# A change to a kernel

A Trainium2 kernel in raw Bass. Each change is traced through the code before it is run; then its result is given, and at the end why.

## The inputs

The reference program's inputs, by name, type and shape:

~~~text
x: float32 [12500, 64]
src: int32 [400000]
dst: int32 [400000]
edge_attr_64: float32 [400000, 64]
edge_type_8: int32 [400000]
node_type_4: int32 [12500]
L0_gnn_W1: float32 [128, 64]
L0_gnn_b1: float32 [64]
L0_gnn_W2: float32 [64, 64]
L0_gnn_b2: float32 [64]
L1_gnn_u: float32 [128, 64]
L1_gnn_W1: float32 [192, 64]
L1_gnn_b1: float32 [64]
L1_gnn_W2: float32 [64, 64]
L1_gnn_b2: float32 [64]
L2_gnn_W_gc: float32 [64, 3]
L2_gnn_b_gc: float32 [1, 3]
L2_gnn_W_lin: float32 [64, 64]
L2_gnn_b_lin: float32 [64]
L3_gnn_Wk: float32 [4, 64, 64]
L3_gnn_Wq: float32 [4, 64, 64]
L3_gnn_Wv: float32 [4, 64, 64]
L3_gnn_Wa: float32 [4, 64, 64]
L3_gnn_rel_att: float32 [4, 8, 16, 16]
L3_gnn_rel_msg: float32 [4, 8, 16, 16]
L3_gnn_rel_pri: float32 [4, 8]
~~~

## The kernel

This version passes the check below. Parts that the changes do not touch are left out, as marked.

~~~python
from contextlib import ExitStack
import concourse.bass as bass
from concourse import mybir
P = 128
SUB = 5
KS = 5
COLS = SUB * KS
F = 64
NB = 7
H, HD, ET, NTY = 4, 16, 8, 4
HR = HD + 1
ROW3 = H * (HR + 1)
AGW = F + 1
KEY = F + 2
PER = 6
GRP, CHUNK = 5, 125
# ... lines 17 to 26 left out
AX = mybir.AxisListType.X
def spread(ap, n):
    return ap.unsqueeze(len(ap.shape)).broadcast_to([*ap.shape, n])
# ... lines 30 to 33 left out
class Link:
    def __init__(self, eng, sem, base):
        self.eng, self.sem, self.base, self.n = eng, sem, base, 0
    def __call__(self, ins):
        ins.then_inc(self.sem, 1)
        self.n += 1
        self.eng.wait_ge(self.sem, self.base + self.n)
def gnn_program(nc, x, src, dst, attr, etype, ntype, w, out):
# ... lines 42 to 47 left out
    NT = -(-N // P)
    NP = NT * P
    NBAT = NT // NB
# ... lines 51 to 64 left out
    tab_t = scratch("tab_t", (NP * ET, 2 * F))
# ... lines 66 to 70 left out
    with ExitStack() as ctx, ExitStack() as ctx_a, ExitStack() as ctx_e, ExitStack() as ctx_b, ExitStack() as ctx_p, ExitStack() as ctx_0, ExitStack() as ctx_1, ExitStack() as ctx_2:
        def sb(name, shape, dt=F32, stack=ctx):
            return stack.enter_context(nc.sbuf_tensor(name, shape, dt))
        def sem(name):
            return ctx.enter_context(nc.semaphore(name))
        pair = [ctx.enter_context(nc.psum_tensor(f"pair{i}", [P, 1024], F32)) for i in range(2)]
        bank = [ctx.enter_context(nc.psum_tensor(f"bank{i}", [P, 512], F32)) for i in range(4)]
# ... lines 78 to 83 left out
        ident = sb("ident", [P, P])
# ... lines 85 to 111 left out
        b1_0 = sb("b1_0", [P, F])
        b2_0 = sb("b2_0", [P, F])
        w2_0 = sb("w2_0", [P, 2, F])
        w1_1 = sb("w1_1", [P, F])
        w1u_1 = sb("w1u_1", [F, F])
        u_col = sb("u_col", [F, 1])
# ... lines 118 to 124 stand in the diff
        w_a3 = sb("w_a3", [F, NTY, F])
        w_rel = sb("w_rel", [P, ET, F])
        pri = sb("pri", [F, H, ET])
        cnt = sb("cnt", [P, NT])
        lo_of = sb("lo_of", [P, NPAIR])
        pair_i = sb("pair_i", [1, 2, NPAIR], I32)
# ... lines 131 to 163 left out
        rat = sb("rat", [F, ET, F], F32, A)
# ... lines 165 to 189 left out
        sm = sb("sm", [P, 8, NB])
# ... lines 191 to 206 left out
        ya = [sb(f"ya{i}", [P, NB, F]) for i in range(3)]
        yb = [sb(f"yb{i}", [P, NB, F]) for i in range(3)]
        sq = sb("sq", [P, NB, F])
        cT = sb("cT", [P, NB, P])
# ... lines 211 to 221 left out
        xmT = [sb(f"xmT{i}", [P, NTY // 2, P], F32, N2) for i in range(2)]
        kvT = [sb(f"kvT{i}", [P, P], F32, N2) for i in range(2)]
        trow = [sb(f"trow{i}", [P, ET, 2 * F], F32, N2) for i in range(2)]
        N2.close()
        sel = sb("sel", [P, NB, NTY, F])
        src_in = sem("sources_in")
        ids_in, w_in, x_in, oob_in = sem("ids_in"), sem("w_in"), sem("x_in"), sem("joins_in")
        pre, prep_m, wprep2, prep_x = sem("pre"), sem("prep_m"), sem("wprep2"), sem("parts_done")
        cst_c = sem("cst_c")
        cst_p, cst_v, zeroed, prep, wprep = sem("cst_p"), sem("cst_v"), sem("zeroed"), sem("prep"), sem("wprep")
        e0_z = sem("starts_zeroed")
        l_st, l_tr, l_ev, l_mm, l_a, l_b, l_ao = [sem("l_" + n) for n in
                                                 ("staged", "tr", "ev", "mm", "a", "b", "a_out")]
        l_out = [sem(f"l_b_out{i}") for i in range(2)]
        a_st, a_col, a_cnt, a_sum, a_base, a_init, a_oh, a_od, a_pos, a_prod, a_adv, a_red, a_idx, a_hist, a_pre, a_done = [
            sem("a_" + n) for n in ("staged", "key_column", "counted", "totals", "base", "start", "onehot", "onehot_dst",
                                    "ranks", "prod", "advance", "hist_step", "index", "hist", "prefix", "indices")]
        a_tab, a_end, a_ctm = sem("a_pair_tables"), sem("a_ends"), sem("a_count_sums")
        a_ld = [sem(f"a_ld{i}") for i in range(2)]
        a_sc = [sem(f"a_scat{i}") for i in range(2)]
        p_ld = [sem(f"p_block{i}") for i in range(PER)]
        p_oh, p_mm, p_ac, p_zero = [sem("p_" + n) for n in ("onehot", "sums", "added", "zeroed")]
        fr, fr_w, scat = sem("first_rows_in"), sem("first_rows_out"), sem("starts_scattered")
        b_p1, b_a, b_s, b_u, b_tr, b_h, b_msg, b_st = [
            sem("b_" + n) for n in ("open", "side", "run", "sum", "tr", "relu", "msg", "staged")]
        c_t1, c_s, c_st = sem("c_keep"), sem("c_run"), sem("c_staged")
        d_q, d_pr, d_ar, d_mp, d_m, d_dm, d_ex, d_wm, d_ta, d_acc, d_st = [
            sem("d_" + n) for n in ("side", "prod", "score", "open", "max", "diff", "exp", "wmsg",
                                    "decay", "acc", "staged")]
        g_in = [sem(f"gat_in{i}") for i in range(KS)]
        e_in = [sem(f"side_in{i}") for i in range(2)]
        r_out = [sem(f"run_out{i}") for i in range(2)]
        k_tl, k_tr, k_ev, k_fu, k_tb, k_row, k_in, k_fix, k_sc = [
            sem("k_" + n) for n in ("tails", "tr", "ev", "full", "trback", "rows", "heads_in", "heads_out", "scan")]
        prv = sem("before_in")
        n_r = [sem(f"n_rows{b}") for b in range(NBAT)]
# ... lines 258 to 272 stand in the diff
        def sides(n, t, tp):
            return 16 * n * tiles_of(tp) + t * 8 + (16 if tp == 0 else 8)
        def gathered(eng, n, t, k):
            eng.wait_ge(g_in[k], (n * T + t) * (16 * SUB) + 16 * SUB)
        def scattered(eng, t, tp):
# ... lines 278 to 295 left out
        def with_products(eng, body, products):
# ... lines 297 to 299 left out
            for first, last, more in ((2, NBAT - 1, True), (NBAT, T - 2, False)):
                with loop(eng, first, last, 2) as t:
# ... lines 302 to 314 left out
        late = [(rat[h * HD:(h + 1) * HD, :, h * HD:(h + 1) * HD], w["L3_rel_att_T"][h]) for h in range(H)]
        loads = late + [
            (w_ab[:, 0, :], W1[0:F, :]), (w_ab[:, 1, :], W1[F:2 * F, :]),
            (w2_0[0:F, 0, :], W2), (w2_0[F:P, 1, :], W2),
            (b1_0[:], wide(w["L0_gnn_b1"])), (b2_0[:], wide(w["L0_gnn_b2"])),
# ... lines 320 to 326 stand in the diff
            for i, n in enumerate(("k", "v", "q")):
                loads.append((w_kvq[ty % 2 * F:ty % 2 * F + F, ty // 2, i * F:(i + 1) * F], w[f"L3_gnn_W{n}"][ty]))
            loads.append((w_a3[:, ty, :], w["L3_gnn_Wa"][ty]))
        for h in range(H):
            loads.append((w_rel[F + h * HD:F + (h + 1) * HD, :, h * HD:(h + 1) * HD],
# ... lines 332 to 337 left out
        def _(sp):
# ... lines 339 to 342 left out
            sp.wait_ge(zeroed, ZR)
# ... lines 344 to 438 left out
                             ).then_inc(n_out[c], 16)
            with loop(sp, 0, NBAT) as b:
                table_out("1", b, tab_x2)
            edge_io("c", None, c_s, run2, F, False)
            t_rows = tab_t.rearrange("(t p e) f -> p t (e f)", p=P, e=ET)
# ... lines 444 to 450 stand in the diff
                        b = b0 + j // NB
                        sp.wait_ge(tq, b + 1)
                        sp.dma_start(node_tiles(tab_q)[:, bass.ds(b * NB, NB), :], side[:, bass.ds(b * NB, NB), :]
                                     ).then_inc(n_out["2"], 16)
            sp.wait_ge(scat, 2 * 16 * NT)
# ... lines 456 to 465 left out
        def _(pool):
            pool.memset(ident[:], 0.0).then_inc(cst_p, 1)
# ... lines 468 to 472 left out
            pool.affine_select(out=ident[:], in_=ident[:], compare_op=ALU.not_equal, fill=1.0, base=0,
# ... lines 474 to 488 left out
            def scatter(t, tp, first):
                pool.wait_ge(a_ld[tp], t * (8 * SUB) + (16 * SUB if tp == 0 else 8 * SUB))
                pool.wait_ge(a_col, t + 1)
                pool.nop(nofuse=True)
                for k in range(KS):
                    pool.wait_ge(a_idx, t * KS + (k + 1))
                    pool.nop(nofuse=True)
# ... lines 496 to 520 left out
            def gathers(c, table, width, staged, per, used):
                def body(t, tp, first):
                    pool.wait_ge(staged, (t + 1) * per)
                    pool.nop(nofuse=True)
                    for k in range(KS):
# ... lines 526 to 529 left out
                        if not first:
                            pool.wait_ge(used, t * KS + (k - 1 if c == "c" else k - KS + 1))
                            pool.nop(nofuse=True)
# ... lines 533 to 558 left out
            for b in range(NBAT):
                pool.wait_ge(tq, b + 1)
# ... lines 561 to 563 left out
            for i in range(2):
                pool.wait_ge(t_o[i], 16 + 8 * NT)
# ... lines 566 to 568 left out
        def _(act):
            act.wait_ge(zeroed, ZR)
            def stage_x(b):
                act.activation(xst[:], x_sb[:, bass.ds(b * NB, NB), :], ACT.Copy).then_inc(l_st, 1)
            def products(b, i):
                act.wait_ge(l_tr, b + 1)
                stage_x(b + 1)
                act.activation(xTs[i][:, 0:4, :], pair[0][0:F, 0:512].rearrange("p (c n) -> p c n", c=4),
                               ACT.Copy).then_inc(l_ev, 1)
                act.activation(xTs[i][:, 4:NB, :], pair[0][0:F, 512:512 + (NB - 4) * P]
                               .rearrange("p (c n) -> p c n", n=P), ACT.Copy).then_inc(l_ev, 1)
                act.wait_ge(l_mm, b + 1)
                act.wait_ge(l_out[i], b * 8 + (16 if i == 0 else 8))
                act.activation(bst[i][:], pair[1][:, 0:NB * P].rearrange("p (c n) -> p c n", n=P)[:, :, F:2 * F],
                               ACT.Copy).then_inc(l_b, 1)
            def stage_a(t, tp):
                cs = bass.ds(t * KS, KS)
                act.activation(st_sh[tp][:], s_hb[:, :, cs], ACT.Copy).then_inc(a_st, 1)
                act.activation(st_dh[tp][:], d_hi[:, :, cs], ACT.Copy).then_inc(a_st, 1)
                act.activation(st_dl[tp][:], d_lo[:, :, cs], ACT.Copy).then_inc(a_st, 1)
            def key_column(t, tp):
                act.activation(at[tp][:, :, :, AGW], src_i[:, :, bass.ds(t * KS, KS)], ACT.Copy).then_inc(a_col, 1)
# ... lines 591 to 606 left out
            def stage(c, st, index, t, tp, with_pen):
                cs = bass.ds(t * KS, KS)
                act.activation(gi[tp][:], index[:, :, cs], ACT.Copy).then_inc(st, 1)
                if not with_pen:
                    act.activation(ct[tp][:], cont[:, :, cs], ACT.Copy).then_inc(st, 1)
                else:
                    act.activation(pn[tp][:], cont[:, :, cs], ACT.Copy, bias=-FAR, scale=FAR).then_inc(st, 1)
            act.wait_ge(a_done, 1)
            stage("b", b_st, src_i, 0, 0, True)
            def phase_b(t, tp, first):
                for k in range(KS):
# ... lines 618 to 622 left out
                    act.activation(hT[q][:, 0:2, :], bank[q][:, 0:256].rearrange("p (c n) -> p c n", c=2),
                                   ACT.Relu).then_inc(b_h, 1)
                    act.activation(hT[q][0:F, 2, :], bank[q][0:F, 256:384], ACT.Relu).then_inc(b_h, 1)
# ... lines 626 to 630 left out
            def root(c, n, lane):
                act.wait_ge(n_s[c], n + 1)
                act.activation(sm[:, lane + 2, :], sm[:, lane + 1, :], ACT.Sqrt, bias=eps_c[:, 0:1], scale=1.0 / F
                               ).then_inc(n_rt[c], 1)
            def node_columns(c, m):
                for i, n, source in ((0, 4, 0), (4, NB - 4, 512)):
                    act.activation(cT[0:m, i:i + n, :], pair[0][0:m, source:source + n * P].rearrange(
                        "p (c n) -> p c n", c=n), ACT.Copy).then_inc(n_ev[c], 1)
            def hidden1(b):
                act.wait_ge(n_m["1"], hidden_made(b))
                for i, n, source in ((0, 4, 0), (4, NB - 4, 512)):
                    act.activation(hTn[0:F, i:i + n, :], pair[1][0:F, source:source + n * P].rearrange(
                        "p (c n) -> p c n", c=n), ACT.Relu, bias=c_1[:, 0:1]).then_inc(n_ev["1"], 1)
            def columns1(b):
                act.wait_ge(n_m["1"], columns_made(b))
                node_columns("1", P)
            def update1(b):
                act.wait_ge(n_m["1"], update_made(b))
                if b >= 3:
                    act.wait_ge(n_use["1"], b - 2)
                act.activation(yb[b % 3][:], bank[0][:, 0:NB * F].rearrange("p (c f) -> p c f", c=NB), ACT.Relu
                               ).then_inc(n_ev["1"], 1)
# ... lines 653 to 666 left out
            act.wait_ge(n_use["1"], NBAT)
            stage("c", c_st, src_i, 0, 0, False)
            def phase_c(t, tp, first):
                if not first:
                    act.wait_ge(c_s, t * KS)
                stage("c", c_st, src_i, t + 1, 1 - tp, False)
# ... lines 673 to 694 stand in the diff
            evac_xm(0)
            evac_kv(0)
            for n in range(NT):
# ... lines 698 to 709 stand in the diff
                for k in range(KS):
                    n = t * KS + k
                    q = (tp + k) % 2
                    act.wait_ge(d_dm, n * 2 + 2)
                    if not (first and k < 2):
# ... lines 715 to 726 left out
            def columns3(b):
                act.wait_ge(n_m["3"], b * 2 + 1)
                for i, n in ((0, 4), (4, NB - 4)):
                    act.activation(cT[0:F, i:i + n, :], bank[i // 4][0:F, 0:n * P].rearrange("p (c n) -> p c n", c=n),
                                   ACT.Copy).then_inc(n_ev["3"], 1)
# ... lines 732 to 737 left out
        def _(pe):
            def transposes(dst_pair, source, m):
                pe.nop(nofuse=True)
                for i in range(NB):
                    last = pe.transpose(dst_pair[0:m, i * P:(i + 1) * P], source[:, i, 0:m], ident[:])
                return last
            pe.wait_ge(cst_v, 3)
            pe.wait_ge(pre, 5)
            def weights():
                pe.wait_ge(wprep, 2)
                for e in range(ET):
                    last = pe.matmul(bank[0][0:F, e * F:(e + 1) * F], rat[:, e, :], rat[:, e, :], start=True, stop=True)
                last.then_inc(prep_m, 1)
                pe.matmul(bank[1][0:F, 0:1], w1u_1[:], u_col[:], start=True, stop=True).then_inc(prep_m, 1)
                pe.wait_ge(wprep, 3)
                for o in range(0, NC, 512):
                    n = min(512, NC - o)
                    last = pe.matmul(pair[0][:, o:o + n], ones[0:1, :], joins[0:1, 0, o:o + n], start=True, stop=True)
                last.then_inc(prep_m, 1)
                pe.wait_ge(wprep, 5)
            def x_products(b, i):
                pe.wait_ge(l_ev, b * 2 + 2)
                pe.wait_ge(l_a, b + 1)
                for c in range(NB):
                    last = pe.matmul(pair[1][:, c * P:(c + 1) * P], xTs[i][:, c, :],
                                     w_ab[:].rearrange("p a f -> p (a f)"), start=True, stop=True)
                last.then_inc(l_mm, 1)
            def products(b, i):
# ... lines 766 to 768 left out
                transposes(pair[0], xst, F).then_inc(l_tr, 1)
                x_products(b, i)
            hist = bank[2][:, 0:NT]
            pe.matmul(hist, zero_bf[:], zero_bf[:, 0:NT], start=True, stop=False, skip_group_check=True)
            acc = bank[3][:, 0:SUB * NT]
            flat = lambda v: v.rearrange("p s h -> p (s h)")
            for s in range(SUB):
                counts = bank[1][0:GRP * HIS, s * (GRP * LOS):(s + 1) * (GRP * LOS)]
                for c in range(CL // CHUNK):
                    n = s * (CL // CHUNK) + c
                    pe.wait_ge(a_cnt, 2 * n + 2)
                    for g in range(0, CHUNK, GRP):
                        last = pe.matmul(counts, of_hi[n % 2][:, g:g + GRP, :].rearrange("p c h -> p (c h)"),
                                         of_lo[n % 2][:, g:g + GRP, :].rearrange("p c h -> p (c h)"),
                                         start=c == 0 and g == 0, stop=c == CL // CHUNK - 1 and g == CHUNK - GRP)
                    last.then_inc(a_ctm, 1)
            pe.wait_ge(a_cnt, 2 * SUB * (CL // CHUNK) + 1)
            pe.matmul(bank[0][:, 0:SUB * NT].rearrange("p (s h) -> p s h", s=SUB), ones[0:GRP * HIS, :],
# ... lines 787 to 790 left out
            def phase_a(t, tp, first):
                for k in range(KS):
# ... lines 793 to 797 left out
                    for s in range(SUB):
                        last = pe.matmul(hist, oh_lo[q][:, s, :], oh_hi[q][:, s, :], start=False, stop=False,
                                         skip_group_check=True)
                    last.then_inc(a_red, 1)
# ... lines 802 to 808 left out
            pe.matmul(bank[0][:, 0:NT], upper[:], deg[:], start=True, stop=True)
            pe.matmul(bank[1][:, 0:NT], ones[:], deg[:], start=True, stop=True).then_inc(a_hist, 1)
            pe.wait_ge(a_end, 1)
            pe.transpose(bank[2][0:NT, 0:P], ends[:, 3, :], ident[:]).then_inc(a_hist, 1)
            pe.wait_ge(a_end, 2)
            for o in range(0, NPAIR, 512):
                n = min(512, NPAIR - o)
                last = pe.matmul(pair[0][:, o:o + n], ones[0:NT, :], past[:, o:o + n], start=True, stop=True)
            last.then_inc(a_hist, 1)
            pe.wait_ge(a_done, 1)
            def rows_T(t, tp, k, early):
# ... lines 820 to 824 left out
                pe.nop(nofuse=True)
                for i in range(2):
                    pe.transpose(bank[q][:, i * P:(i + 1) * P],
                                 ub[q][:, 2 * i:2 * i + 2, :].rearrange("p s f -> p (s f)"), ident[:])
                pe.transpose(bank[q][0:F, 2 * P:3 * P], ub[q][:, 4, :], ident[:]).then_inc(b_tr, 1)
            def messages(t, tp, k, early):
# ... lines 831 to 835 left out
                o = bank[2 + q]
# ... lines 837 to 841 left out
            def bucket_sums(j, i, early):
# ... lines 843 to 845 left out
                for s in range(SUB):
                    last = pe.matmul(pair[i % 2][:, 0:AGW], ohb[i % 2][:, s, :], blk[i][:, s, 0:AGW],
                                     start=(s == 0), stop=(s == SUB - 1))
                last.then_inc(p_mm, 1)
# ... lines 850 to 860 left out
            def carry(n, width, parts):
                pe.wait_ge(k_tl, n + 1)
                for j in range(parts):
                    for s in range(SUB):
                        last = pe.transpose(pair[j][0:width, s * P:(s + 1) * P], tails[:, s, j, 0:width], ident[:])
                last.then_inc(k_tr, 1)
                pe.wait_ge(k_fu, n + 1)
                for j in range(parts):
                    into = carT[0:width, j, 0:NC].rearrange("w (p s) -> w s p", s=SUB)
                    for s in range(SUB):
                        last = pe.transpose(bank[j][:, s * width:(s + 1) * width], into[:, s, :],
                                            ident[0:width, 0:width])
                last.then_inc(k_tb, 1)
            carry(0, F, 1)
            def columns1(b):
                pe.wait_ge(n_v["1"], b + 1)
                transposes(pair[0], comb[b % 3], 2 * F).then_inc(n_m["1"], 1)
            columns1(0)
            for b in range(NBAT):
                pe.wait_ge(n_ev["1"], columns_done(b))
                for i, n in ((0, 4), (4, NB - 4)):
                    last = pe.matmul(pair[1][0:F, i * P:(i + n) * P], w1_1[:],
                                     cT[:, i:i + n, :].rearrange("p c n -> p (c n)"), start=True, stop=True)
                last.then_inc(n_m["1"], 1)
                if b + 1 < NBAT:
                    columns1(b + 1)
                pe.wait_ge(n_ev["1"], hidden_done(b))
                for i in range(NB):
                    last = pe.matmul(bank[0][:, i * F:(i + 1) * F], hTn[:, i, :], w2_1[:], start=True, stop=True)
                last.then_inc(n_m["1"], 1)
            carry(1, F, 1)
            def columns2(b):
# ... lines 893 to 914 stand in the diff
                pe.wait_ge(ta1, n + 1)
# ... lines 916 to 936 stand in the diff
                products2(b)
            xm_T(0)
            project(0)
            for n in range(NT):
                b, j = n // NB, n % NB
                if n + 1 < NT:
                    xm_T(n + 1)
                typed_rows(n)
# ... lines 945 to 953 stand in the diff
                pe.wait_ge(n_v["3"], b + 1)
                pe.nop(nofuse=True)
                for i in range(NB):
                    last = pe.transpose(bank[i // 4][0:F, i % 4 * P:(i % 4 + 1) * P], ya[b % 3][:, i, :], ident[:])
                last.then_inc(n_m["3"], 1)
                pe.wait_ge(n_ev["3"], b * 2 + 2)
                if b:
                    pe.wait_ge(tv, NBAT + b)
                for i in range(NB):
                    o = pair[1][:, i * 256:(i + 1) * 256] if i < 4 else pair[0][:, (i - 4) * 256:(i - 3) * 256]
                    last = pe.matmul(o, cT[0:F, i, :], w_a3[:].rearrange("p a f -> p (a f)"),
                                     start=True, stop=True)
                last.then_inc(n_m["3"], 1)
        @block.vector
        def _(v):
            TT = v.tensor_tensor
            TS = v.tensor_scalar
            tokens = iter(range(20))
            def token():
                i = next(tokens)
                return v.memset(marks[:, i:i + 1], 0.0)
            v.memset(zeros[:], 0.0).then_inc(zeroed, 1)
# ... lines 976 to 981 stand in the diff
            v.memset(cont[:, :, 0:1], 0.0).then_inc(zeroed, 1)
            v.memset(nt_i[:], 0).then_inc(zeroed, 1)
# ... lines 984 to 990 stand in the diff
                v.memset(at[i][:, :, :, F:F + 1], 1.0).then_inc(pre, 1)
            v.memset(zero_bf[:], 0.0).then_inc(pre, 1)
            v.memset(eps_c[:], LN_EPS).then_inc(pre, 1)
            v.memset(nmask[:, :, NT:NT + 1], 0.0).then_inc(pre, 1)
            v.memset(before_i[:, 0:1], -1).then_inc(zeroed, 1)
# ... lines 996 to 998 left out
            v.tensor_copy(idn_bf[:], ident[:]).then_inc(cst_v, 1)
# ... lines 1000 to 1002 left out
            link(TS(lo_bf[:], upper[:], -1.0, 1.0, ALU.mult, ALU.add))
            v.wait_ge(zeroed, ZR)
            v.wait_ge(src_in, 16)
            def part(parts, ids_, *ops):
                link(TS(part_i[:], ids_[:, :, 0:CL], *ops))
# ... lines 1008 to 1013 left out
            for s in range(SUB):
                for c in range(CL // CHUNK):
# ... lines 1016 to 1018 left out
                    TT(of_hi[n % 2][:], spread_mid(iota_bf[:, 0:HIS], CHUNK), spread(d_hi[:, s, cols_], HIS), ALU.is_equal
                       ).then_inc(a_cnt, 1)
                    TT(of_lo[n % 2][:], spread_mid(iota_bf[:, 0:LOS], CHUNK), spread(d_lo[:, s, cols_], LOS), ALU.is_equal
# ... lines 1022 to 1024 left out
            for s in range(SUB):
                link(TT(joint[:, s], bank[1][0:GRP * HIS, s * (GRP * LOS):(s + 1) * (GRP * LOS)]
                        .rearrange("p (c l) -> p c l", c=GRP), spread(own_c[:], LOS), ALU.mult))
            link(v.tensor_reduce(by_lo[:], joint[:].rearrange("p s c l -> p s l c"), AX, ALU.add))
            for s in range(SUB):
                link(TT(by_h[:, s].rearrange("p (h l) -> p h l", h=HIS), spread_mid(by_lo[:, s], HIS), spread(own_h[:], LOS),
                        ALU.mult))
            token().then_inc(a_cnt, 1)
# ... lines 1033 to 1035 left out
            link(v.tensor_copy(cntp[:], bank[0][:, 0:SUB * NT].rearrange("p (s h) -> p s h", s=SUB)))
            link(v.tensor_reduce(ends[:, 0, :], cntp[:].rearrange("p s h -> p h s"), AX, ALU.add))
            v.tensor_tensor_scan(ends[:, 1, :], ones[:, 0:NT], ends[:, 0, :], 0.0, ALU.mult, ALU.add).then_inc(ch_pre, 1)
# ... lines 1039 to 1043 left out
            token().then_inc(a_base, 1)
            link(TS(part_i[:], dst_i[:], 127, None, ALU.bitwise_and))
            v.tensor_copy(d_lo[:, :, 0:CL], part_i[:]).then_inc(prep, 1)
            def heads_of_chains():
# ... lines 1048 to 1050 left out
                link(TT(same[:], dst_i[:], spread(first_i[:], CL), ALU.is_equal))
                link(v.tensor_reduce(head_n[:], same[:], AX, ALU.add))
# ... lines 1053 to 1056 left out
                link(TS(apart[:], apart[:], SKIP, None, ALU.mult))
                link(TT(joined_x[:], head_x[:], apart[:], ALU.add))
                link(v.scalar_tensor_tensor(t_idx[:, :, 0:CL], src_i[:, :, 0:CL], float(ET), t_idx[:, :, 0:CL],
                                            ALU.mult, ALU.add))
            def weights():
# ... lines 1062 to 1066 left out
                link(TS(pri[:], pri[:], 1.0 / float(HD) ** 0.5, None, ALU.mult))
                v.wait_ge(x_in, 64)
                for ty in range(NTY):
                    TS(nmask[:, ty, 0:NT], nt_i[:], float(ty), None, ALU.is_equal).then_inc(wprep2, 1)
                token().then_inc(wprep, 2)
# ... lines 1072 to 1074 left out
                link(TT(joins[0:1, 0, :], joins[0:1, 0, :], joins[0:1, 1, :], ALU.mult))
                token().then_inc(wprep, 1)
                v.wait_ge(prep_m, 3)
                TT(w_rel[0:F, :, 0:F].rearrange("p e (h d) -> p e h d", h=H),
                   bank[0][0:F, :].rearrange("p (e h d) -> p e h d", e=ET, h=H),
                   spread(pri[:].rearrange("p h e -> p e h"), HD), ALU.mult).then_inc(wprep, 1)
                TT(c_1[:], bank[1][0:F, 0:1], b1_1[:], ALU.add).then_inc(wprep2, 1)
                link(v.tensor_copy(fj[:], pair[0][:, 0:NC]))
                TS(fjp[:], fj[:], 1.0, FAR, ALU.subtract, ALU.mult).then_inc(wprep, 1)
            def side_rows(b, i):
# ... lines 1085 to 1087 left out
                TT(side[:, bass.ds(b * NB, NB), :],
                   pair[1][:, 0:NB * P].rearrange("p (c n) -> p c n", n=P)[:, :, 0:F],
# ... lines 1090 to 1104 left out
            def positions(t, tp, k, first):
# ... lines 1106 to 1113 left out
                with nc.allow_low_precision(reason="one whole number of each row is not zero"):
                    v.tensor_reduce(ag_idx[tp][:, k, :], prod[q][:], AX, ALU.add).then_inc(a_idx, 1)
# ... lines 1116 to 1126 left out
            v.tensor_copy(deg[:], bank[2][:, 0:NT]).then_inc(a_pre, 1)
# ... lines 1128 to 1130 left out
            v.tensor_tensor_scan(W(1), ones[:, 0:NT], W(0), 0.0, ALU.mult, ALU.add).then_inc(ch_pre, 1)
# ... lines 1132 to 1152 left out
            TS(past[:], jj[0:NT, :], endT[:, 0:1], None, ALU.is_gt).then_inc(a_end, 1)
# ... lines 1154 to 1157 left out
            TS(pair_i[0:1, 1, :], pair[0][0:1, 0:NPAIR], float(NT - 1), None, ALU.min).then_inc(a_tab, 1)
# ... lines 1159 to 1168 left out
            token().then_inc(a_done, 1)
            def cols(a, b):
                return a[:, b * NB:(b + 1) * NB]
            def x_rows(b):
                return x_sb[:, b * NB:(b + 1) * NB, :]
# ... lines 1174 to 1183 left out
            def open_max(t, tp, k, first):
                TT(p1[:], previous(tp, k, F, first), spread(pn[tp][:, :, k], F), ALU.add).then_inc(b_p1, 1)
# ... lines 1186 to 1197 left out
            def open_bucket(t, i, first):
# ... lines 1199 to 1202 left out
                v.scalar_tensor_tensor(ohb[i % 2][:], spread_mid(iota_bf[:], SUB), lo_of[:, bass.ds(j, 1)],
                                       spread(blk[i][:, :, AGW], P), ALU.add, ALU.is_equal).then_inc(p_oh, 1)
            def add_bucket(j, i, first):
# ... lines 1206 to 1210 left out
                TT(cnt[:, bass.ds(tile, 1)], cnt[:, bass.ds(tile, 1)], pair[i % 2][:, F:AGW], ALU.add).then_inc(p_ac, 1)
# ... lines 1212 to 1247 left out
            def carry(n, width, parts, run_done):
# ... lines 1249 to 1251 left out
                else:
# ... lines 1253 to 1255 left out
                    v.tensor_copy(o[:, :, 1], spread(r[:, :, :, HR], HR)).then_inc(k_tl, 1)
                v.wait_ge(k_tr, n + 1)
                for j in range(parts):
                    klink(v.tensor_copy(tailT[0:width, j, :].rearrange("w (p s) -> w s p", s=SUB),
                                       pair[j][0:width, 0:NC].rearrange("w (s p) -> w s p", s=SUB)))
# ... lines 1261 to 1267 left out
                elif n == 1:
                    v.tensor_tensor_scan(upto(0), J0, tT(0), 0.0, ALU.mult, ALU.add).then_inc(k_fu, 1)
                else:
# ... lines 1271 to 1276 left out
                    klink(TT(tT(0), tT(0), fT(1), ALU.mult))
                    v.tensor_tensor_scan(upto(0), fT(0), tT(0), 0.0, ALU.mult, ALU.add).then_inc(k_fu, 1)
                v.wait_ge(k_tb, n + 1)
                v.wait_ge(k_in, 16 * SUB * (n + 1))
                if parts == 1:
                    TT(heads[:, :, 0:width], heads[:, :, 0:width],
                       bank[0][:, 0:SUB * width].rearrange("p (s f) -> p s f", s=SUB), ALU.max if n == 0 else ALU.add
                       ).then_inc(k_row, 1)
                else:
                    o = heads[:].rearrange("p s (h d) -> p s h d", h=H)
                    i0, i1 = [bank[j][:, 0:SUB * width].rearrange("p (s h d) -> p s h d", s=SUB, h=H) for j in (0, 1)]
# ... lines 1288 to 1292 left out
                    klink(TT(o[:, :, :, 0:HR], o[:, :, :, 0:HR], spread(hw[:, 1], HR), ALU.mult))
                    klink(TT(kept, i0, spread(hw[:, 2], HR), ALU.mult))
                    TT(o[:, :, :, 0:HR], o[:, :, :, 0:HR], kept, ALU.add).then_inc(k_row, 1)
            def norm(c, link, y, lane, roots, dst):
                mean, var, std, scale = [sm[:, lane + i, :] for i in range(4)]
                link(v.tensor_reduce(mean, y, AX, ALU.add))
                link(TS(mean, mean, -1.0 / F, None, ALU.mult))
                link(TT(y, y, spread(mean, F), ALU.add))
                link(TT(sq[:], y, y, ALU.mult))
                v.tensor_reduce(var, sq[:], AX, ALU.add).then_inc(n_s[c], 1)
                v.wait_ge(n_rt[c], roots)
                link(v.reciprocal(scale, std))
                return TT(dst, y, spread(scale, F), ALU.mult)
# ... lines 1306 to 1315 left out
            link1, link2, link3 = [Link(v, ch_n[c], 0) for c in "123"]
            roots = {c: 0 for c in "123"}
            def root_of(c):
                roots[c] += 1
                return roots[c]
            def gather1(b):
                y, both = ya[b % 3][:], comb[b % 3]
                r = rows_in(b, 0)
                link1(TT(y, r[:, :, 0:F], spread(cols(dmask, b), F), ALU.mult))
                link1(TT(y, y, x_rows(b), ALU.add))
                if b >= 3:
                    v.wait_ge(n_m["1"], columns_made(b - 3))
                link1(norm("1", link1, y, 0, root_of("1"), both[:, :, 0:F]))
                TT(both[:, :, F:2 * F], side[:, b * NB:(b + 1) * NB, :], spread(cols(cnt, b), F), ALU.mult
                   ).then_inc(n_v["1"], 1)
            def update1(b):
                y = yb[b % 3][:]
                v.wait_ge(n_ev["1"], update_done(b))
                link1(TT(y, y, comb[b % 3][:, :, 0:F], ALU.add))
                norm("1", link1, y, 4, root_of("1"), x_rows(b)).then_inc(n_use["1"], 1)
                v.wait_ge(n_use["1"], b + 1)
            klink(TS(cnt[:], cnt[:], 1.0, None, ALU.max))
            klink(v.reciprocal(cnt[:], cnt[:]))
# ... lines 1339 to 1343 left out
            def phase_c(t, tp, first):
                v.wait_ge(c_st, t * 2 + 2)
                v.wait_ge(r_out[tp], sides(1, t, tp))
                for k in range(KS):
# ... lines 1348 to 1350 left out
                    TT(p1[:], previous(tp, k, F, first), spread(ct[tp][:, :, k], F), ALU.mult).then_inc(c_t1, 1)
                    v.wait_ge(c_t1, n + 1)
                    gathered(v, 1, t, k)
                    TT(run_view(tp, F)[:, :, k, :], p1[:], gat[:, k, :, 0:F], ALU.add).then_inc(c_s, 1)
            each_iteration(v, phase_c)
            def gather2(b):
                r = rows_in(b, 1)
# ... lines 1358 to 1365 stand in the diff
                link2(TT(g, o[:, :, F:F + 3], spread_mid(bgc[:], NB), ALU.add))
                link2(TS(g, g, 0.0, None, ALU.max))
# ... lines 1368 to 1377 stand in the diff
                TT(xm[b % 2][:], x_rows(b).unsqueeze(2).broadcast_to([P, NB, NTY, F]),
# ... lines 1379 to 1399 stand in the diff
            def before3(tp, k, first):
                if k:
                    return rows3(tp)[:, :, k - 1]
                return zrow if first else rows3(1 - tp)[:, :, KS - 1]
            def weigh(t, tp, k):
                n, q = t * KS + k, (tp + k) % 2
                v.wait_ge(d_ex, n * 2 + 2)
                TT(wm[q][:, :, :, 0:HD], gat[:, k, :, F:2 * F].rearrange("p s (h d) -> p s h d", h=H),
                   spread(wm[q][:, :, :, HD], HD), ALU.mult).then_inc(d_wm, 1)
            def decay(t, tp, k, first):
# ... lines 1410 to 1412 left out
                TT(ta[:], before3(tp, k, first)[:, :, :, 0:HR], spread(al[q][:], HR), ALU.mult).then_inc(d_ta, 1)
# ... lines 1414 to 1418 left out
            def phase_d(t, tp, first):
# ... lines 1420 to 1422 left out
                for k in range(KS):
# ... lines 1424 to 1428 left out
                    v.nop(nofuse=True)
# ... lines 1430 to 1432 left out
                    TT(pr[:], gat[:, k, :, 0:F], cur[:], ALU.mult).then_inc(d_pr, 1)
# ... lines 1434 to 1439 left out
                    v.tensor_reduce(ar[:], pr[:].rearrange("p s (h d) -> p s h d", h=H), AX, ALU.add
# ... lines 1441 to 1443 left out
                    TT(mp[:], before3(tp, k, first)[:, :, :, HR], spread(pn[tp][:, :, k], H), ALU.add
# ... lines 1445 to 1458 left out
            def gather3(b):
                a = rows_in(b, 2).rearrange("p c (h d) -> p c h d", h=H)
                inv = s4[:, b % 3]
                if b >= 3:
                    v.wait_ge(n_v["3"], b - 2)
                    v.wait_ge(n_m["3"], (b - 3) * 2 + 1)
                link3(v.reciprocal(inv, a[:, :, :, HD]))
                link3(TT(inv, inv, spread(cols(dmask, b), H), ALU.mult))
                TT(ya[b % 3][:].rearrange("p c (h d) -> p c h d", h=H), a[:, :, :, 0:HD], spread(inv, HD), ALU.mult
                   ).then_inc(n_v["3"], 1)
            def update3(b):
                z = yb[b % 3][:]
                v.wait_ge(n_m["3"], b * 2 + 2)
                for c0, n, o in ((0, 4, pair[1]), (4, NB - 4, pair[0])):
                    ins = TT(sel[:, c0:c0 + n], o[:, 0:n * 256].rearrange("p (c a f) -> p c a f", c=n, a=NTY),
                             nmask[:, :, b * NB + c0:b * NB + c0 + n].rearrange("p y t -> p t y").unsqueeze(3)
                             .broadcast_to([P, n, NTY, F]), ALU.mult)
                    if c0 == 0:
                        link3(ins)
                    else:
                        ins.then_inc(tv, 1)
                v.wait_ge(tv, NBAT + b + 1)
                link3(TT(sel[:, :, 0:2], sel[:, :, 0:2], sel[:, :, 2:4], ALU.add))
                link3(TT(z, sel[:, :, 0], x_rows(b), ALU.add))
                link3(TT(z, z, sel[:, :, 1], ALU.add))
                norm("3", link3, z, 4, root_of("3"), x_rows(b)).then_inc(n_use["3"], 1)
# ... lines 1485 to 1488 left out
_WEIGHTS = ["L0_gnn_W1", "L0_gnn_b1", "L0_gnn_W2", "L0_gnn_b2", "L1_gnn_u", "L1_gnn_W1", "L1_gnn_b1",
            "L1_gnn_W2", "L1_gnn_b2", "L2_gnn_W_gc", "L2_gnn_b_gc", "L2_gnn_b_lin", "L3_gnn_Wk", "L3_gnn_Wq",
            "L3_gnn_Wv", "L3_gnn_Wa", "L3_gnn_rel_msg", "L3_gnn_rel_pri"]
def kernel(**inputs):
# ... lines 1493 to 1498 left out
    laid["L2_W_lin_T"] = _np.ascontiguousarray(_np.asarray(inputs["L2_gnn_W_lin"]).T)
# ... lines 1500 to 1509 left out
~~~

## The check

Each version is built for the chip and then run in the instruction-level simulator with its race detector on. The run must end, and the outputs must be finite and agree with the reference within bounds. A version can fail by a data race, a semaphore race, a deadlock, NaN or inf, wrong values, a read of memory that it has not written, or a refusal by the build. The simulator fills memory that was never written with NaN and refuses most reads of bytes that still belong to an earlier tile. The race detector takes semaphore waits and drains, with what follows from them, as order. Queue order serves between TensorE's matmuls and transposes, except in the row-tile case below; on another engine it does not order a compute instruction's write after an earlier compute instruction's read, whatever the distance. It also counts as data races, when nothing orders them, two engines on one PSUM bank and 32-partition quadrant, reads included; two matmuls from different row tiles of one tiling mode into one bank and quadrant; and two Pool instructions in which different Q7 cores both read or both write the same 16 partitions, the cores being counted from each operand's start partition. A wait on an engine's compute instruction covers its earlier compute instructions. Most reads of SBUF or PSUM bytes last written under another tensor's name are refused, padding included.

## Change 1, to the kernel above

~~~diff
--- before.py
+++ after.py
@@ -118,7 +118,7 @@
         b1_1 = sb("b1_1", [F, 1])
         c_1 = sb("c_1", [F, 1])
         w2_1 = sb("w2_1", [F + 1, F])
-        w_2 = sb("w_2", [F, F + 3])
+        w_2 = sb("w_2", [P, 2, F + 3])
         bgc = sb("bgc", [P, 3])
         blin = sb("blin", [P, F])
         w_kvq = sb("w_kvq", [P, NTY // 2, 3 * F])
@@ -258,15 +258,16 @@
         n_use, n_v, n_s, n_rt, n_m, n_ev = [{c: sem(f"n{c}_{n}") for c in "123"} for n in
                                             ("used", "dve", "squares", "root", "pe", "act")]
         n_out = {c: sem(f"n{c}_out") for c in "12"}
-        tp1, tp2, tp4, tq = sem("t_xT"), sem("t_proj"), sem("t_prod"), sem("t_queries")
-        ta1, ta2, ta3, tv = sem("t_xT_sb"), sem("t_kvT_sb"), sem("t_rows"), sem("t_masked")
+        tp1, tp2, tp3, tp4, tq = sem("t_xT"), sem("t_proj"), sem("t_query_mm"), sem("t_prod"), sem("t_queries")
+        ta1, ta2, ta3, tv = sem("t_xT_sb"), sem("t_kvT_sb"), sem("t_key_rows"), sem("t_masked")
+        tv3 = sem("t_value_rows")
         t_o = [sem(f"t_out{i}") for i in range(2)]
         ch_pre, ch_k = sem("ch_pre"), sem("ch_k")
         ch_n = {c: sem(f"ch_n{c}") for c in "123"}
         o_out = sem("out_written")
         def run_view(tp, width):
             return run_sb[tp][:, :, 0:KS * width].rearrange("p s (k f) -> p s k f", f=width)
-        ZR = 10
+        ZR = 11
         SPREAD = [[0], [1], [2, 3], [4], [5]]
         def tiles_of(tp):
             return (T + 1 - tp) // 2
@@ -320,7 +321,8 @@
             (w1_1[:], w["L1_gnn_W1"][0:2 * F, :]), (w1u_1[:], w["L1_gnn_W1"][2 * F:3 * F, :]),
             (u_col[:], col(w["L1_gnn_u"][0])), (b1_1[:], col(w["L1_gnn_b1"])),
             (w2_1[0:F, :], w["L1_gnn_W2"]), (w2_1[F:F + 1, :], w["L1_gnn_b2"].rearrange("(a n) -> a n", a=1)),
-            (w_2[:, 0:F], w["L2_W_lin_T"]), (w_2[:, F:F + 3], w["L2_gnn_W_gc"]),
+            (w_2[0:F, 0, 0:F], w["L2_W_lin_T"]), (w_2[0:F, 0, F:F + 3], w["L2_gnn_W_gc"]),
+            (w_2[F:P, 1, 0:F], w["L2_W_lin_T"]), (w_2[F:P, 1, F:F + 3], w["L2_gnn_W_gc"]),
             (bgc[:], wide(w["L2_gnn_b_gc"][0])), (blin[:], wide(w["L2_gnn_b_lin"])),
         ]
         for ty in range(NTY):
@@ -444,7 +446,8 @@
             with loop(sp, 0, NBAT - 1, 2) as b0:
                 for j in range(2 * NB):
                     n = b0 * NB + j
-                    sp.wait_ge(ta3, n * 2 + 4)
+                    sp.wait_ge(ta3, n + 1)
+                    sp.wait_ge(tv3, n + 1)
                     sp.dma_start(t_rows[:, bass.ds(n, 1), :], trow[j % 2][:].rearrange("p e f -> p (e f)").unsqueeze(1)
                                  ).then_inc(t_o[j % 2], 16)
                     if j % NB == NB - 1:
@@ -673,22 +676,22 @@
             each_iteration(act, phase_c)
             def columns2(b):
                 act.wait_ge(n_m["2"], b * 2 + 1)
-                node_columns("2", F)
+                act.activation(cT[:, 0:NB // 2, :], bank[1][:, 0:NB // 2 * P].rearrange("p (c n) -> p c n", n=P),
+                               ACT.Copy).then_inc(n_ev["2"], 1)
+                act.activation(cT[0:F, NB // 2, :], bank[1][0:F, NB // 2 * P:(NB // 2 + 1) * P], ACT.Copy
+                               ).then_inc(n_ev["2"], 1)
             def evac_xm(n):
                 act.wait_ge(tp1, n + 1)
-                act.activation(xmT[n % 2][:], bank[0][:, n % 2 * 256:n % 2 * 256 + 256].rearrange("p (a n) -> p a n", a=2),
+                act.activation(xmT[n % 2][:], bank[0][:, 0:2 * P].rearrange("p (a n) -> p a n", a=2),
                                ACT.Copy).then_inc(ta1, 1)
             def evac_kv(n):
                 act.wait_ge(tp2, n + 1)
-                act.activation(kvT[n % 2][:], bank[1][:, n % 2 * P:n % 2 * P + P], ACT.Copy).then_inc(ta2, 1)
-            def evac_rows(n):
-                for hb in range(2):
-                    act.wait_ge(tp4, n * 2 + (hb + 1))
-                    if hb == 0:
-                        act.wait_ge(t_o[n % 2], 16 * (n // 2) + 16)
-                    act.activation(trow[n % 2][:, :, hb * F:(hb + 1) * F],
-                                   pair[1][:, 512 * hb:512 * hb + 512].rearrange("p (e f) -> p e f", e=ET),
-                                   ACT.Copy).then_inc(ta3, 1)
+                act.activation(kvT[n % 2][:], bank[0][:, (2 + n % 2) * P:(3 + n % 2) * P], ACT.Copy).then_inc(ta2, 1)
+            def key_rows(n):
+                act.wait_ge(tp4, n * 2 + 1)
+                act.wait_ge(t_o[n % 2], 16 * (n // 2) + 16)
+                act.activation(trow[n % 2][:, :, 0:F], pair[1 - n % 2][:, 0:512].rearrange("p (e f) -> p e f", e=ET),
+                               ACT.Copy).then_inc(ta3, 1)
             columns2(0)
             root("2", 0, 4)
             columns2(1)
@@ -698,12 +701,11 @@
                 b, j = n // NB, n % NB
                 if n + 1 < NT:
                     evac_xm(n + 1)
-                evac_rows(n)
-                if n + 1 < NT:
                     evac_kv(n + 1)
-                if j == 1 and b + 1 < NBAT:
+                if j == 3 and b + 1 < NBAT:
                     root("2", b + 1, 4)
-                if j == 2 and b + 2 < NBAT:
+                key_rows(n)
+                if j == 3 and b + 2 < NBAT:
                     columns2(b + 2)
             stage("d", d_st, t_idx, 0, 0, True)
             def phase_d(t, tp, first):
@@ -893,22 +895,28 @@
                 pe.wait_ge(n_v["2"], b + 1)
                 if b:
                     pe.wait_ge(n_ev["2"], 2 * b)
-                transposes(pair[0], ya[b % 3], F).then_inc(n_m["2"], 1)
+                pe.nop(nofuse=True)
+                for i in range(NB // 2):
+                    pe.transpose(bank[1][:, i * P:(i + 1) * P],
+                                 ya[b % 3][:, 2 * i:2 * i + 2, :].rearrange("p c f -> p (c f)"), ident[:])
+                pe.transpose(bank[1][0:F, NB // 2 * P:(NB // 2 + 1) * P], ya[b % 3][:, NB - 1, :], ident[:]
+                             ).then_inc(n_m["2"], 1)
             def products2(b):
                 pe.wait_ge(n_ev["2"], 2 * b + 2)
                 if b:
                     pe.wait_ge(n_s["2"], b)
-                for i in range(NB):
-                    last = pe.matmul(bank[2][:, i * (F + 3):(i + 1) * (F + 3)], cT[0:F, i, :], w_2[:],
-                                     start=True, stop=True)
-                last.then_inc(n_m["2"], 1)
+                for i in range(NB // 2):
+                    pe.matmul(bank[2][:, 2 * i * (F + 3):2 * (i + 1) * (F + 3)], cT[:, i, :],
+                              w_2[:].rearrange("p a f -> p (a f)"), start=True, stop=True)
+                pe.matmul(bank[2][:, (NB - 1) * (F + 3):NB * (F + 3)], cT[0:F, NB // 2, :], w_2[0:F, 0, :],
+                          start=True, stop=True).then_inc(n_m["2"], 1)
             def xm_T(n):
                 pe.wait_ge(tv, n // NB + 1)
-                if n >= 2:
-                    pe.wait_ge(ta1, n - 1)
+                if n:
+                    pe.wait_ge(ta1, n)
                 pe.nop(nofuse=True)
                 for a in range(2):
-                    last = pe.transpose(bank[0][:, (2 * (n % 2) + a) * P:(2 * (n % 2) + a + 1) * P],
+                    last = pe.transpose(bank[0][:, a * P:(a + 1) * P],
                                         xm[n // NB % 2][:, n % NB, 2 * a:2 * a + 2, :].rearrange("p a f -> p (a f)"), ident[:])
                 last.then_inc(tp1, 1)
             def project(n):
@@ -916,21 +924,24 @@
                 if n >= 2:
                     pe.wait_ge(ta2, n - 1)
                 for a in range(2):
-                    pe.matmul(bank[1][:, n % 2 * P:n % 2 * P + P], w_kvq[:, a, 0:2 * F], xmT[n % 2][:, a, :],
-                              start=(a == 0), stop=(a == 1))
+                    last = pe.matmul(bank[0][:, (2 + n % 2) * P:(3 + n % 2) * P], w_kvq[:, a, 0:2 * F], xmT[n % 2][:, a, :],
+                                     start=(a == 0), stop=(a == 1))
+                last.then_inc(tp2, 1)
                 if n % NB == 0 and n:
                     pe.wait_ge(tq, n // NB)
                 for a in range(2):
                     last = pe.matmul(bank[3][:, n % NB * F:n % NB * F + F], xmT[n % 2][:, a, :],
                                      w_kvq[:, a, 2 * F:3 * F], start=(a == 0), stop=(a == 1))
-                last.then_inc(tp2, 1)
+                last.then_inc(tp3, 1)
             def typed_rows(n):
                 pe.wait_ge(ta2, n + 1)
-                pe.wait_ge(ta3, n * 2 + 2)
+                if n >= 2:
+                    pe.wait_ge(ta3, n - 1)
+                    pe.wait_ge(tv3, n - 1)
                 pe.nop(nofuse=True)
                 for g in range(2):
                     rows_ = slice(g * F, (g + 1) * F)
-                    pe.matmul(pair[1][:, g * 512:(g + 1) * 512], kvT[n % 2][rows_, :],
+                    pe.matmul(pair[1 - n % 2][:, g * 512:(g + 1) * 512], kvT[n % 2][rows_, :],
                               w_rel[rows_].rearrange("p e f -> p (e f)"), start=True, stop=True).then_inc(tp4, 1)
             for b in range(2):
                 columns2(b)
@@ -945,9 +956,9 @@
                 if n + 1 < NT:
                     project(n + 1)
                 if b + 2 < NBAT:
-                    if j == 1:
+                    if j == 3:
                         columns2(b + 2)
-                    if j == 4:
+                    if j == 5:
                         products2(b + 2)
             carry(2, H * HR, 2)
             for b in range(NBAT):
@@ -976,6 +987,7 @@
             v.memset(x_sb[:, NT - 1:NT + NB, :], 0.0).then_inc(zeroed, 1)
             v.memset(w_rel[:], 0.0).then_inc(zeroed, 1)
             v.memset(w2_0[:], 0.0).then_inc(zeroed, 1)
+            v.memset(w_2[:], 0.0).then_inc(zeroed, 1)
             v.memset(src_i[:, :, CL:CL + KS], 0).then_inc(zeroed, 1)
             v.memset(t_idx[:, :, CL:CL + KS], 0).then_inc(zeroed, 1)
             v.memset(cont[:, :, CL:CL + KS], 0.0).then_inc(zeroed, 1)
@@ -984,7 +996,6 @@
             for sems in (r_out, t_o, l_out):
                 for q in sems:
                     token().then_inc(q, 16)
-            token().then_inc(ta3, 2)
             token().then_inc(l_a, 1)
             v.memset(ones[:], 1.0).then_inc(cst_v, 1)
             for i in range(2):
@@ -1358,8 +1369,7 @@
                 if b >= 3:
                     v.wait_ge(n_m["2"], (b - 3) * 2 + 1)
                 TT(ya[b % 3][:], r[:, :, 0:F], spread(cols(dr, b), F), ALU.mult).then_inc(n_v["2"], 1)
-            def update2(b):
-                z = yb[b % 3][:]
+            def gates2(b):
                 o = bank[2][:, 0:NB * (F + 3)].rearrange("p (c f) -> p c f", c=NB)
                 g = sq[:, :, 0:3]
                 v.wait_ge(n_m["2"], b * 2 + 2)
@@ -1368,10 +1378,23 @@
                 link2(v.tensor_reduce(sm[:, 0, :], g, AX, ALU.max))
                 link2(TT(g, g, spread(sm[:, 0, :], 3), ALU.is_equal))
                 link2(v.tensor_reduce(sm[:, 1, :], g, AX, ALU.add))
+            def centre2(b):
+                z = yb[b % 3][:]
+                o = bank[2][:, 0:NB * (F + 3)].rearrange("p (c f) -> p c f", c=NB)
+                mean = sm[:, 4, :]
                 link2(TT(z, o[:, :, 0:F], spread(sm[:, 1, :], F), ALU.mult))
                 link2(TT(z, z, x_rows(b), ALU.add))
-                link2(norm("2", link2, z, 4, root_of("2"), x_rows(b)))
-                typed(b)
+                link2(v.tensor_reduce(mean, z, AX, ALU.add))
+                link2(TS(mean, mean, -1.0 / F, None, ALU.mult))
+                link2(TT(z, z, spread(mean, F), ALU.add))
+            def squares2(b):
+                z = yb[b % 3][:]
+                link2(TT(sq[:], z, z, ALU.mult))
+                v.tensor_reduce(sm[:, 5, :], sq[:], AX, ALU.add).then_inc(n_s["2"], 1)
+            def scale2(b):
+                v.wait_ge(n_rt["2"], b + 1)
+                link2(v.reciprocal(sm[:, 7, :], sm[:, 6, :]))
+                link2(TT(x_rows(b), yb[b % 3][:], spread(sm[:, 7, :], F), ALU.mult))
             def typed(b):
                 if b >= 2:
                     v.wait_ge(tp1, NB * (b - 1))
@@ -1379,21 +1402,43 @@
                    nmask[:, :, b * NB:(b + 1) * NB].rearrange("p y t -> p t y").unsqueeze(3).broadcast_to([P, NB, NTY, F]),
                    ALU.mult).then_inc(tv, 1)
             def queries(b):
-                v.wait_ge(tp2, NB * (b + 1))
+                v.wait_ge(tp3, NB * (b + 1))
                 v.tensor_copy(side[:, b * NB:(b + 1) * NB, :], bank[3][:, 0:NB * F].rearrange("p (c f) -> p c f", c=NB)
                               ).then_inc(tq, 1)
+            def value_rows(n):
+                v.wait_ge(tp4, n * 2 + 2)
+                v.wait_ge(t_o[n % 2], 16 * (n // 2) + 16)
+                v.tensor_copy(trow[n % 2][:, :, F:2 * F], pair[1 - n % 2][:, 512:1024].rearrange("p (e f) -> p e f", e=ET)
+                              ).then_inc(tv3, 1)
             carry(1, F, 1, c_s)
             gather2(0)
             gather2(1)
-            update2(0)
+            gates2(0)
+            centre2(0)
+            squares2(0)
+            scale2(0)
+            typed(0)
             for b in range(NBAT):
-                if b:
-                    queries(b - 1)
+                n0 = b * NB
+                value_rows(n0)
                 if b + 2 < NBAT:
                     gather2(b + 2)
                 if b + 1 < NBAT:
-                    update2(b + 1)
-            queries(NBAT - 1)
+                    gates2(b + 1)
+                value_rows(n0 + 1)
+                if b + 1 < NBAT:
+                    centre2(b + 1)
+                value_rows(n0 + 2)
+                if b + 1 < NBAT:
+                    squares2(b + 1)
+                value_rows(n0 + 3)
+                if b + 1 < NBAT:
+                    scale2(b + 1)
+                    typed(b + 1)
+                value_rows(n0 + 4)
+                value_rows(n0 + 5)
+                queries(b)
+                value_rows(n0 + 6)
             def rows3(tp):
                 return run_sb[tp][:].rearrange("p s (k h d) -> p s k h d", k=KS, h=H)
             zrow = zst[:].rearrange("p s (h d) -> p s h d", h=H)
~~~

### Trace

1. The diff, hunk by hunk.
 - `w_2` goes from [F, F+3] to [P, 2, F+3].
 - `tp3` and `tv3` are new; `ta3` now counts key rows only; ZR goes from 10 to 11.
 - The loads of `w_2` become four, on two partition halves.
 - The sync engine waits for `ta3` and `tv3` at n+1.
 - ACT: `columns2` reads bank[1]; `evac_xm` reads bank[0] columns 0:256; `evac_kv` reads bank[0] columns 256 to 512; `evac_rows` becomes `key_rows`, reading pair[1 - n%2]. The loop order changes.
 - PE: `columns2` makes paired transposes into bank[1]; `products2` uses the block weight; `xm_T` has one buffer; `project` puts kv into bank[0]; `typed_rows` alternates pairs.
 - PE loop: columns at j 3, products at j 5.
 - DVE: a memset of `w_2`; the token on `ta3` goes away.
 - DVE: `update2` is split into gates, centre, squares and scale; `value_rows` is added; the loop is interleaved.

2. `w_2`: growth is (134-67)*4 = 268 bytes per partition, small. The memset adds one `zeroed` increment and ZR rises by one. The loads follow `sp.wait_ge(zeroed, ZR)`, so the zero quarters stay and the DMAs land later. The off-diagonal blocks [0:F, 1] and [F:P, 0] hold zeros, so `cT[:, i, :]` against 134 columns gives the rows of tile 2i and then those of tile 2i+1. The last tile uses K=64 and columns 402:469, within 512. No fault in the layout.

3. `columns2`: NB//2 = 3, so the pairs fill bank[1] columns 0:384 and the seventh tile 384:512 on partitions 0:F. ACT reads exactly those regions and increments `n_ev["2"]` twice, matching the wait for 2*b+2. For b=1 PE waits for `n_ev["2"]` at 2 before overwriting bank[1]. Bank[1] no longer has a kv reader, so this bank is clean.

4. `products2(b)` waits for `n_s["2"]` at b. `squares2(b-1)` follows both readers of bank[2], in `gates2` and `centre2`, through the linked chain. That closes the reuse of bank[2].

5. Can the interleaved loops deadlock? Take b=0. `value_rows(0)` needs `tp4` at 2 from `typed_rows(0)`, which needs `ta2` at 1. PE at n=1 writes the other pair with no row wait; at n=2 it needs `ta3` and `tv3` at 1. DVE next runs `gather2(2)` and `gates2(1)`, which need `n_m["2"]` at 4, given before the loop by `products2(1)`. `squares2(1)` comes after `value_rows(2)`. ACT's `root("2", 1, 4)` at j=3 comes after `key_rows(2)`, so `n_s` at 2 is reachable. `typed_rows(3)` needs `ta2` at 4, from the `evac_kv(3)` issued at ACT trip 2. `scale2(1)` after `value_rows(3)` then proceeds. PE's `xm_T(7)` at n=6 needs `tv` at 2 from `typed(1)`, issued after `value_rows(3)`. `queries(0)` needs `tp3` at 7 from `project(6)`, PE trip 5; `project(7)` then needs `tq` at 1. On the last b the guarded calls drop out together. No cycle shows.

6. The row pairs: trip n writes pair[1 - n%2]; ACT reads its first bank and DVE its second. Trip n+2 waits for `ta3` and `tv3` at n+1, that is, for both readers of n. The two g halves use separate banks, so their different row tiles do not meet in one bank. The `trow` writers both wait for `t_o[n % 2]` at 16*(n//2)+16: n=0 takes the initial token, n=2 the first store. The store waits for both halves. These accesses are ordered.

7. Bank[0] now holds both xm (0:256) and kv (256:512). Does anything keep PE out of it while ACT reads the kv part? The printed PE order is `xm_T(0)`, `project(0)`, then at n=0 `xm_T(1)`, `typed_rows(0)`, `project(1)`. In `project(0)`, `pe.wait_ge(ta1, n + 1)` waits for 1, then the kv matmuls write bank[0] columns 256:384 and give `tp2` = 1. ACT's `evac_kv(0)` starts on `act.wait_ge(tp2, n + 1)` and reads those columns on all 128 partitions, ending with `ta2` = 1.

8. Meanwhile PE issues the two query matmuls into bank[3] and reaches `xm_T(1)`. Its waits are `tv` at 1, already met, and `if n: pe.wait_ge(ta1, n)`, `ta1` at 1, also already met in `project(0)`. The two transposes then write bank[0] columns 0:256, partitions 0:128. The first wait for `ta2` at 1 is in `typed_rows(0)`, after `xm_T(1)` in program order. So the ACT read of bank[0] and the PE write into it have no order between them.

9. Could an indirect order close it? `ta1` at n+1 comes from `evac_xm(n)`, which stands on ACT before `evac_kv(n)`, so it covers only `evac_kv(n-1)`. A middle trip, n=3: `xm_T(4)` waits for `ta1` at 4, from `evac_xm(3)`, while `evac_kv(3)` starts on the `tp2` = 4 just given. The same gap. For n=6, `tv` at 2 comes from DVE's `typed(1)`, whose chain reaches `value_rows(3)` and so not kv 6. The last `xm_T`, NT-1, has the same gap against `evac_kv(NT-2)`. In the other direction, ACT waits only for `tp2`, given before `xm_T(n+1)`.

10. Disjoint columns do not help: the Trainium skill's PSUM page says two engines on one bank and quadrant collide even at different addresses, a TensorE write against a ScalarE read included. The old code kept xm in bank[0] and kv in bank[1], so this pair did not exist there.

11. Other uses of bank[0]: `project(n+1)` writes kv after `ta1` at n+2 and after `typed_rows(n)` took `ta2` at n+1, so it is ordered against both ACT reads. The only hole is `xm_T(n+1)` against `evac_kv(n)`.

12. Weighing: no build refusal, cycle or unwritten read appears before this point. The bank conflict arises already at n=0, with no ordering line on any path, and recurs every trip. The forecast is a data race on PSUM bank[0] between PE transposes and the ACT copy of kv.

Verdict before the run: it fails with a data race (chance of passing: 4 in 100).

### Result

The version failed with a data race.

~~~text
PsumBankConflict: PSUM bank conflict (core 0): Activation READ(bank0) and the earlier PE WRITE(bank0) both use PSUM bank 4, partitions 0-31, and nothing orders them: the earlier instruction is PE instruction #12984 and engine Activation is only synchronized with PE instructions through #12980.
Prior Instruction I-7676 :  PE Matmult out=[dt.float32@bank0_set+128:[[512, 128], [1, 128]]] in=[dt.float32@ident_set:[[128, 128], [1, 128]], dt.float32@xm0_set+384:[[1792, 128], [1, 128]]] start_tensor_calc=True stop_tensor_calc=True is_transpose=True tile_size=(128, 128) tile_position=(0, 0)  update:S[t_xT]++1
Current Instruction I-4670 : ACT Activation wait:S[t_proj]>=1 out=[dt.float32@kvT0_set:[[128, 128], [1, 128]]] in=[dt.float32@bank0_set+256:[[512, 128], [1, 128]], 0, 1, 0] func=ActivationFunctionType.Copy  update:S[t_kvT_sb]++1
~~~

## Trying a fix

Steps 7 to 9 found this fault: the message's Prior is `xm_T(1)`'s second transpose (bank0 column 128), its Current is `evac_kv(0)` (column 256, `t_proj` at 1). `xm_T(n)` must also wait for `ta2` at n; that keeps the new bank layout.

~~~diff
--- before.py
+++ after.py
@@ -915,4 +915,5 @@
                 if n:
                     pe.wait_ge(ta1, n)
+                    pe.wait_ge(ta2, n)
                 pe.nop(nofuse=True)
                 for a in range(2):
~~~

`ta2` at n means `evac_kv(n-1)` has finished before `xm_T(n)` writes bank[0], on every trip. No cycle arises: that copy needs only `project(n-1)`, earlier on PE, and on ACT it precedes `key_rows(n-2)`. The kv write still follows `evac_xm` through `ta1`. The risk left is a second fault hidden behind the first, perhaps in left-out lines; the printed waits on the row pairs, bank[1], bank[2] and bank[3] look closed. Chance of passing: 86 in 100.

The patched version passed the check.

The run confirms that `ta2` at n cures the conflict in the simulator (not run on a chip). `xm_T(n)` now gives up its overlap with `evac_kv(n-1)`; the new bank layout stays. The forecast's "needs only `project(n-1)`" is too narrow: from n=3 on, ACT order also puts that copy after `key_rows(n-3)`, which waits for `tp4` and `t_o`. The pass shows that no cycle follows.

## Why change 1 failed

The rule comes from the check and from the PSUM page: a PE write and an ACT read on one bank and quadrant need an order, disjoint columns or not. Before the change the product sat in bank[1], where `typed_rows(n)` waits for `ta2` before `project(n+1)` writes.

A chip would be harmed when the two overlap: an error is raised and the reader mostly gets wrong data. Not run on a chip.

The trace in hindsight. The forecast was right. Step 8 decided it, and step 7 gives the matching read.

Step 12 is false in "recurs every trip": `if n + 1 < NT` leaves out trip NT-1, so the pair exists for n from 0 to NT-2, as step 9 itself has it.

The failed run settles the doubt in step 9 about an indirect order for the first trip. It does not settle step 5's walk, which rests partly on the left-out helper `rows_in`, called by `gather2`. The patched version does: it only adds a wait and still ends, so the waits of the failing version close no cycle either. Its pass also shows that, with the added wait in place, no other use of bank[0] is unordered, which agrees with step 11.

To carry over. When a change moves one stage's PSUM output into a bank that another stage already uses, check that every access of either stage is ordered, one way or the other, against the other stage's accesses from another engine to the same bank and quadrant. Disjoint columns are no protection within one bank and quadrant.
